# A change to a kernel

A Trainium2 kernel in raw Bass for eight cores. Each change is traced through the code before it is run; then its result is given, and at the end why.

## The inputs

From the reference program:

~~~python
kernel_name = 'mk_prb_d1_jaxref_1024_a4d800'
def setup_inputs(seed: int = 0):
    np.random.seed(seed)
    _w = jnp.asarray
    def _L0_attn_setup():
        import jax, jax.numpy as jnp
        import numpy as np
        B, S, H = (2, 8192, 1024)
        NUM_HEADS = 16
        HEAD_DIM = H // NUM_HEADS
        KERNEL = 7
        DILATION = 1
        SCALE = 1.0 / np.sqrt(HEAD_DIM)
        key = jax.random.key(seed)
        ks = jax.random.split(key, 9)
        init = 0.02
        return {'hidden_states': jax.random.normal(ks[0], (B, S, H), dtype=jnp.float32), 'w_q': jax.random.normal(ks[1], (H, H), dtype=jnp.float32) * init, 'b_q': jnp.zeros((H,), dtype=jnp.float32), 'w_k': jax.random.normal(ks[2], (H, H), dtype=jnp.float32) * init, 'b_k': jnp.zeros((H,), dtype=jnp.float32), 'w_v': jax.random.normal(ks[3], (H, H), dtype=jnp.float32) * init, 'b_v': jnp.zeros((H,), dtype=jnp.float32), 'w_o': jax.random.normal(ks[4], (H, H), dtype=jnp.float32) * init, 'b_o': jnp.zeros((H,), dtype=jnp.float32)}
    _L0_attn_in = _L0_attn_setup()
    def _L0_ffn_setup():
        import jax, jax.numpy as jnp
        import numpy as np
        EPS = 1e-05
        @jax.custom_vjp
        def ste_quantize(w):
            scale = jnp.maximum(jnp.mean(jnp.abs(w)), EPS)
            return jnp.clip(jnp.round(w / scale), -1.0, 1.0)
        def _ste_fwd(w):
            return (ste_quantize(w), None)
        def _ste_bwd(_, g):
            return (g,)
        ste_quantize.defvjp(_ste_fwd, _ste_bwd)
        key = jax.random.key(seed)
        k1, k2 = jax.random.split(key)
        x = jax.random.normal(k1, (8, 8192, 1024), dtype=jnp.float32)
        weight = jax.random.normal(k2, (1024, 1024), dtype=jnp.float32) * 0.02
        return {'x': x, 'weight': weight}
    _L0_ffn_in = _L0_ffn_setup()
    _d = {
        "L0_attn_hidden_states": _L0_attn_in["hidden_states"],
        "L0_attn_w_q": _L0_attn_in["w_q"],
        "L0_attn_b_q": _L0_attn_in["b_q"],
        "L0_attn_w_k": _L0_attn_in["w_k"],
        "L0_attn_b_k": _L0_attn_in["b_k"],
        "L0_attn_w_v": _L0_attn_in["w_v"],
        "L0_attn_b_v": _L0_attn_in["b_v"],
        "L0_attn_w_o": _L0_attn_in["w_o"],
        "L0_attn_b_o": _L0_attn_in["b_o"],
        "L0_ffn_weight": _L0_ffn_in["weight"],
    }
    _x0 = _d["L0_attn_hidden_states"]
    _d["L0_attn_hidden_states"] = jax.random.normal(jax.random.fold_in(jax.random.key(seed), 1), (2, 16384, 1024), dtype=_x0.dtype)
    del _x0
    return _d
~~~

## The kernel

This version passes the check below.

~~~python
import contextlib
import ml_dtypes
import numpy as np
import concourse.bass as bass
import concourse.mybir as mybir
from concourse.bass_utils import run_bass_kernel_spmd
F32 = mybir.dt.float32
BF16 = mybir.dt.bfloat16
AF = mybir.ActivationFunctionType
ALU = mybir.AluOpType
AX = mybir.AxisListType
H = 1024
NC = 8
OWN = 4096
BQ = 58
BK = 64
TQ = 2 * BQ
KW = 128
NW = 36
NBLK = 71
BW = 4
NB = 9
NT = OWN // 128
NXT = 33
ROWS = 128 * NXT
RING = 1536
XW = 2048
AR = 384
NEG = -1.0e30
TQB = BW * TQ
KB = TQB + 6
ROW = 64 + BQ
def n_q(b):
    return min(TQB, OWN - TQB * b)
def n_blk(w):
    return min(2, NBLK - 2 * w)
def n_k(b):
    return BQ * (min(2 * BW, NBLK - 2 * BW * b) - 1) + BK
def last_tile(b):
    return (TQB * b + n_k(b) - 1) // 128
def last_window(t):
    return (128 * t + 127) // TQ
def out_step(t):
    return last_window(t) + 1
def out_tile(s):
    return next((t for t in range(NT) if out_step(t) == s), None)
def qk_of(s):
    b, j = divmod(s + 6, BW)
    return (b, 2 * j) if 2 <= b < NB else None
def tile_steps():
    at = {}
    for i in range(NXT - 1, 7, -1):
        b = next(b for b in range(NB) if last_tile(b) >= i)
        at[i] = min(BW * b - 7, at.get(i + 1, NW) - 1)
    at[8], at[9] = 0, 1
    return at
TILE_STEP = tile_steps()
def x_tiles(s):
    return [i for i in range(8, NXT) if TILE_STEP[i] == s]
def xend():
    reads = [(TQB * b, n_k(b)) for b in range(NB)] + [(TQB * b + 3, n_q(b)) for b in range(NB)]
    reads += [(BQ * j, BK) for j in range(NBLK)] + [(128 * t + 3, 128) for t in range(NT)]
    return max(u % RING + n for u, n in reads)
XEND = xend()
def build_program():
    nc = bass.Bass("TRN2", target_bir_lowering=False)
    x_h = nc.dram_tensor("x", [ROWS, H], F32, kind="ExternalInput").ap()
    w_h = {n: nc.dram_tensor(n, [H, H], F32, kind="ExternalInput").ap() for n in ("wq", "wk", "wo", "wft")}
    w_h["wv"] = nc.dram_tensor("wv", [256, 4 * H], F32, kind="ExternalInput").ap()
    bias_h = nc.dram_tensor("bias", [128, 24], F32, kind="ExternalInput").ap()
    bo_h = nc.dram_tensor("bo", [128, H], F32, kind="ExternalInput").ap()
    id_h = nc.dram_tensor("idm", [128, 128], BF16, kind="ExternalInput").ap()
    mk_h = nc.dram_tensor("mk", [128, 3 * BK], F32, kind="ExternalInput").ap()
    out_h = nc.dram_tensor("out", [OWN, H], F32, kind="ExternalOutput").ap()
    NR = 2
    with contextlib.ExitStack() as st:
        def sb(name, cols, dt):
            return st.enter_context(nc.sbuf_tensor(name, [128, cols], dt))
        def ps(name, cols):
            return st.enter_context(nc.psum_tensor(name, [128, cols], F32))
        def sem(name):
            return st.enter_context(nc.semaphore("s_" + name))
        w_b = {n: sb(n + "_b", 8 * H, BF16) for n in ("wq", "wk", "wv", "wo", "wft")}
        xnt = sb("xnt", 8 * XW, BF16)
        qt = [sb(f"qt{k}", 8 * TQB, BF16) for k in range(2)]
        kt = [sb(f"kt{k}", 8 * KB, BF16) for k in range(2)]
        v_sb = [sb(f"v{k}", H, BF16) for k in range(2)]
        x_sb = [sb(f"x{k}", H, F32) for k in range(3)]
        xn = [sb(f"xn{k}", H, BF16) for k in range(2)]
        sm = [sb(f"sm{k}", H, F32) for k in range(2)]
        en = [sb(f"en{k}", H, BF16) for k in range(2)]
        et = [sb(f"et{k}", H, BF16) for k in range(2)]
        att = sb("att", 8 * AR, BF16)
        xr = [sb(f"xr{k}", H, F32) for k in range(NR)]
        brow = sb("brow", H, F32)
        neg = [sb(f"neg{k}", H, BF16) for k in range(2)]
        idm = sb("idm_sb", 128, BF16)
        mk = sb("mk_sb", 3 * BK, F32)
        bias = sb("bias_sb", 24, F32)
        bq8 = sb("bq8", 8, F32)
        ones = sb("ones", 128, F32)
        cst = sb("cst", 2, F32)
        bst = [sb(f"bst{k}", 12, F32) for k in range(2)]
        mv = [sb(f"mv{k}", 4, F32) for k in range(2)]
        nmx = [sb(f"nmx{k}", 16, F32) for k in range(2)]
        den = [sb(f"den{k}", 16, F32) for k in range(2)]
        rec = [sb(f"rec{k}", 16, F32) for k in range(2)]
        wab = sb("wab", 16, F32)
        p_p, p_s, p_a, p_t = ps("p_p", 1536), ps("p_s", 1024), ps("p_a", 1024), ps("p_t", 512)
        t_bank = [p_t[:, :].bitcast(BF16), p_a[:, 0:512].bitcast(BF16)]
        xnt_c = xnt[:, :].rearrange("p (c n) -> p c n", c=8, n=XW)
        wf32 = ([att[:, 0:2 * H].bitcast(F32).rearrange("p (a n) -> p a n", a=2, n=512)]
                + [xnt_c[:, 2 * k:2 * k + 2, 1024:2048].bitcast(F32) for k in range(4)]
                + [brow[:, :].rearrange("p (a n) -> p a n", a=2, n=512)]
                + [xr[k][:, :].rearrange("p (a n) -> p a n", a=2, n=512) for k in range(2)])
        x_mem = [x_sb[0], x_sb[1], x_sb[2], sm[0], sm[1]]
        x_slot = [i if i < 5 else i - 5 if i < 8 else (i - 8) % 3 for i in range(NXT)]
        x_use = [sum(x_slot[j] == x_slot[i] for j in range(i + 1)) for i in range(NXT)]
        x_prev = [max((j for j in range(i) if x_slot[j] == x_slot[i]), default=None) for i in range(NXT)]
        s_x = [sem(f"x{k}") for k in range(5)]
        s_xr = [sem(f"xr{k}") for k in range(NR)]
        s_st = [sem(f"st{k}") for k in range(NR)]
        s_wq = [sem(f"wq{c}") for c in range(8)]
        s_wk = [sem(f"wk{c}") for c in range(8)]
        s_wv = [sem(f"wv{c}") for c in range(4)]
        s_wo = [sem(f"wo{c}") for c in range(4)]
        s_wf = [sem(f"wf{k}") for k in range(8)]
        s_idm, s_bias, s_mk, s_bo = sem("idm"), sem("bias"), sem("mk"), sem("bo")
        s_cst, s_bq8, s_zero = sem("cst"), sem("bq8"), sem("zero")
        s_stat, s_mv, s_ln, s_rstd, s_xn = sem("stat"), sem("mv"), sem("ln"), sem("rstd"), sem("xn")
        s_txn, s_xnt = sem("txn"), sem("xnt")
        s_qj, s_kj, s_vj = sem("qj"), sem("kj"), sem("vj")
        s_qe, s_ke, s_ve, s_ka = sem("qe"), sem("ke"), sem("ve"), sem("ka")
        s_s, s_add, s_nmx, s_exp, s_rec, s_en = (sem("s"), sem("add"), sem("nmx"), sem("exp"),
                                                 sem("rec"), sem("en"))
        s_te, s_et, s_av, s_att, s_o, s_out, s_xrb = (sem("te"), sem("et"), sem("av"), sem("att"), sem("o"),
                                                      sem("out"), sem("xrb"))
        s_wad, s_wsum, s_wtot, s_wsc, s_wthr = (sem("wad"), sem("wsum"), sem("wtot"),
                                                sem("wsc"), sem("wthr"))
        s_wdn, s_tern, s_last = sem("wdn"), sem("tern"), sem("last")
        block = st.enter_context(nc.Block())
        def xcols(k, u, n):
            return xnt[:, k * XW + u % RING:k * XW + u % RING + n]
        def wrapped(i):
            return max(0, min(128, XEND - RING - 128 * (i % 12))) if i >= RING // 128 else 0
        def k_done(b, c):
            return (s_ka, 8 * b + c + 1) if b < 2 else (s_ke, 8 * (b - 2) + c + 1)
        order = [("q", n) for n in range(8)] + [("k", n) for n in range(8)] + [("q", n) for n in range(8, 16)]
        order += [("k", n) for n in range(8, 16)] + [("v", 0), ("v", 1)]
        for s in range(NW + 1):
            if s + 1 < NW:
                order += [("v", 2 * s + 2 + j) for j in range(n_blk(s + 1))]
            n = 8 * qk_of(s)[0] + qk_of(s)[1] if qk_of(s) else None
            if qk_of(s):
                order += [("q", n), ("k", n)]
            if out_tile(s) is not None:
                order.append(("o", 2 * out_tile(s)))
            if qk_of(s):
                order.append(("q", n + 1))
            if out_tile(s) is not None:
                order.append(("o", 2 * out_tile(s) + 1))
            if qk_of(s):
                order.append(("k", n + 1))
        bank_of = {job: 512 * (n % 3) for n, job in enumerate(order)}
        @block.sync
        def _(e):
            def x_load(i):
                if x_prev[i] is not None:
                    e.wait_ge(s_xn, x_prev[i] + 1)
                e.dma_start(x_mem[x_slot[i]][:, :], x_h[128 * i:128 * i + 128, :]).then_inc(s_x[x_slot[i]], 16)
            def xr_load(t):
                if t >= NR:
                    e.wait_ge(s_st[t % NR], 16 * (t // NR))
                e.dma_start(xr[t % NR][:, :], x_h[128 * t + 3:128 * t + 131, :]).then_inc(s_xr[t % NR], 16)
            x_load(0)
            x_load(1)
            e.dma_start(idm[:, :], id_h[:, :]).then_inc(s_idm, 16)
            x_load(2)
            x_load(3)
            e.dma_start(bias[:, :], bias_h[:, :]).then_inc(s_bias, 16)
            e.wait_ge(s_wq[4], 16)
            x_load(4)
            x_load(5)
            e.wait_ge(s_wq[7], 16)
            x_load(6)
            x_load(7)
            e.dma_start(mk[:, :], mk_h[:, :]).then_inc(s_mk, 16)
            e.wait_ge(s_wk[5], 16)
            for k in range(8):
                e.dma_start(wf32[k], w_h["wft"][128 * k:128 * k + 128, :].rearrange(
                    "p (a n) -> p a n", a=2, n=512)).then_inc(s_wf[k], 16)
            e.wait_ge(s_wv[1], 16)
            x_load(8)
            x_load(9)
            x_load(10)
            for s in range(NW):
                t = out_tile(s)
                for i in x_tiles(s):
                    if i + 3 < NXT:
                        x_load(i + 3)
                if s == 0:
                    e.wait_ge(s_tern, 8)
                    e.dma_start(brow[:, :], bo_h[:, :]).then_inc(s_bo, 16)
                    xr_load(0)
                    xr_load(1)
                if t is not None and 1 <= t and t + 1 < NT:
                    xr_load(t + 1)
            for j in range(2):
                e.wait_ge(s_out, 2 * NT - 1 + j)
                e.dma_start(out_h[128 * (NT - 1):, 512 * j:512 * j + 512],
                            xr[(NT - 1) % NR][:, 512 * j:512 * j + 512]).then_inc(s_last, 16)
            for t in range(NT - 1 - NR, NT - 1):
                e.wait_ge(s_st[t % NR], 16 * (t // NR + 1))
            e.wait_ge(s_last, 32)
        @block.gpsimd
        def _(e):
            def store(t):
                e.wait_ge(s_out, 2 * t + 2)
                e.dma_start(out_h[128 * t:128 * t + 128, :], xr[t % NR][:, :]).then_inc(s_st[t % NR], 16)
            def xr_bias(t):
                e.wait_ge(s_xr[t % NR], 16 * (t // NR + 1))
                e.tensor_tensor(xr[t % NR][:, :], xr[t % NR][:, :], brow[:, :], ALU.add).then_inc(s_xrb, 1)
            e.wait_ge(s_x[1], 16)
            for c in range(8):
                e.dma_start(w_b["wq"][:, H * c:H * c + H], w_h["wq"][128 * c:128 * c + 128, :]).then_inc(s_wq[c], 16)
            for c in range(8):
                e.dma_start(w_b["wk"][:, H * c:H * c + H], w_h["wk"][128 * c:128 * c + 128, :]).then_inc(s_wk[c], 16)
            e.wait_ge(s_wf[5], 16)
            for n in range(4):
                j, a = divmod(n, 2)
                e.dma_start(w_b["wv"][:, 4096 * j + 2048 * a:4096 * j + 2048 * a + 2048],
                            w_h["wv"][128 * j:128 * j + 128, 2048 * a:2048 * a + 2048]).then_inc(s_wv[n], 16)
            for n in range(4):
                e.dma_start(w_b["wo"][:, 2 * n * H:2 * n * H + 2 * H].rearrange("p (c n) -> p c n", c=2, n=H),
                            w_h["wo"][256 * n:256 * n + 256, :].rearrange("(c p) n -> p c n", c=2, p=128)
                            ).then_inc(s_wo[n], 16)
            e.wait_ge(s_bo, 16)
            xr_bias(0)
            for t in range(NT - 1):
                xr_bias(t + 1)
                store(t)
        @block.tensor
        def _(e):
            evicted = []
            t_free = [(s_xnt, 0), (s_xnt, 0)]
            def next_bank(job, ev, count):
                n = len(evicted)
                assert order[n] == job
                if n >= 3:
                    e.wait_ge(*evicted[n - 3])
                evicted.append((ev, count))
                return bank_of[job]
            def next_t(m, ev, count):
                if t_free[m][1]:
                    e.wait_ge(*t_free[m])
                t_free[m] = (ev, count)
                return t_bank[m]
            def xn_by_pe(i):
                e.wait_ge(s_xn, i + 1)
                if i == 0:
                    e.wait_ge(s_idm, 16)
                p = next_t(i % 2 if i < 8 else 0, s_xnt, i + 1)
                for c in range(8):
                    op = e.transpose(p[:, KW * c:KW * c + KW], xn[i % 2][:, 128 * c:128 * c + 128], idm[:, :])
                op.then_inc(s_txn, 1)
            def e_by_pe(w):
                e.wait_ge(s_en, w + 1)
                p = next_t(0, s_et, w + 1)
                for c in range(8):
                    op = e.transpose(p[:, KW * c:KW * c + KW], en[w % 2][:, KW * c:KW * c + KW], idm[:, :])
                op.then_inc(s_te, 1)
            def q_job(b, c):
                bank = next_bank(("q", 8 * b + c), s_qe, 8 * b + c + 1)
                if b == 0:
                    e.wait_ge(s_wq[c], 16)
                if c == 0:
                    e.wait_ge(s_xnt, last_tile(b) + 1)
                for k in range(8):
                    op = e.matmul(p_p[:, bank:bank + n_q(b)], w_b["wq"][:, c * H + 128 * k:c * H + 128 * k + 128],
                                  xcols(k, TQB * b + 3, n_q(b)), start=(k == 0), stop=(k == 7))
                op.then_inc(s_qj, 1)
            def k_job(b, c):
                bank = next_bank(("k", 8 * b + c), *k_done(b, c))
                if b == 0:
                    e.wait_ge(s_wk[c], 16)
                for k in range(8):
                    op = e.matmul(p_p[:, bank:bank + n_k(b)], w_b["wk"][:, c * H + 128 * k:c * H + 128 * k + 128],
                                  xcols(k, TQB * b, n_k(b)), start=(k == 0), stop=(k == 7))
                op.then_inc(s_kj, 1)
            def v_job(w, j):
                bank = next_bank(("v", 2 * w + j), s_ve, 2 * w + j + 1)
                if w == 0 and j == 0:
                    for n in range(4):
                        e.wait_ge(s_wv[n], 16)
                for k in range(8):
                    for par in range(2):
                        op = e.matmul(p_p[64 * par:64 * par + 64, bank:bank + 512], xcols(k, TQ * w + BQ * j, BK),
                                      w_b["wv"][:, 4096 * par + 512 * k:4096 * par + 512 * k + 512],
                                      start=(k == 0), stop=(k == 7))
                op.then_inc(s_vj, 1)
            def scores(w):
                b, a = divmod(w, BW)
                if a == 0:
                    e.wait_ge(s_qe, 8 * b + 8)
                    e.wait_ge(*k_done(b, 7))
                if w >= 1:
                    e.wait_ge(s_add, w)
                else:
                    e.wait_ge(s_zero, 1)
                for c in range(8):
                    for j in range(n_blk(w)):
                        for par in range(2):
                            rows = slice(64 * par, 64 * par + 64)
                            at = a * TQ + BQ * j
                            op = e.matmul(p_s[64 * j:64 * j + BQ, 512 * par + BK * c:512 * par + BK * c + BK],
                                          qt[b % 2][rows, c * TQB + at:c * TQB + at + BQ],
                                          kt[b % 2][rows, c * KB + at:c * KB + at + BK],
                                          start=True, stop=True)
                op.then_inc(s_s, 1)
            def att_v(w):
                e.wait_ge(s_et, w + 1)
                e.wait_ge(s_ve, 2 * w + n_blk(w))
                if w >= 1:
                    e.wait_ge(s_att, w)
                else:
                    e.wait_ge(s_xnt, 8)
                    e.wait_ge(s_wsc, 1)
                for c in range(8):
                    for j in range(n_blk(w)):
                        for par in range(2):
                            h = (c + 4 * par) % 8
                            rows = slice(64 * par, 64 * par + 64)
                            at = 512 * (h // 4) + TQ * (h % 4) + BQ * j
                            op = e.matmul(p_a[rows, at:at + BQ],
                                          v_sb[w % 2][rows, 512 * j + 64 * h:512 * j + 64 * h + 64],
                                          et[w % 2][rows, KW * h + 64 * j:KW * h + 64 * j + BQ],
                                          start=True, stop=True)
                op.then_inc(s_av, 1)
            def out_job(t, j):
                feed_forward(t, j)
                attention_out(t, j)
            def feed_forward(t, j):
                bank = next_bank(("o", 2 * t + j), s_out, 2 * t + j + 1)
                if t == 0 and j == 0:
                    e.wait_ge(s_tern, 8)
                for k in range(8):
                    e.matmul(p_p[:, bank:bank + 512], xcols(k, 128 * t + 3, 128),
                             w_b["wft"][:, k * H + 512 * j:k * H + 512 * j + 512], start=(k == 0), stop=False)
            def attention_out(t, j):
                bank = bank_of["o", 2 * t + j]
                if t == 0 and j == 0:
                    for n in range(4):
                        e.wait_ge(s_wo[n], 16)
                e.wait_ge(s_att, last_window(t) + 1)
                for k in range(8):
                    op = e.matmul(p_p[:, bank:bank + 512],
                                  att[:, k * AR + 128 * t % AR:k * AR + 128 * t % AR + 128],
                                  w_b["wo"][:, k * H + 512 * j:k * H + 512 * j + 512],
                                  start=False, stop=(k == 7))
                op.then_inc(s_o, 1)
            for i in range(4):
                xn_by_pe(i)
            for c in range(8):
                q_job(0, c)
            for c in range(8):
                k_job(0, c)
                if c in (2, 4, 6):
                    xn_by_pe(c // 2 + 3)
            xn_by_pe(7)
            scores(0)
            for c in range(8):
                q_job(1, c)
                if c == 1:
                    scores(1)
            for c in range(8):
                k_job(1, c)
                if c == 1:
                    e.wait_ge(s_wsum, 1)
                    e.matmul(p_a[:, 512:513], ones[:, :], wab[:, 8:9], start=True, stop=True).then_inc(s_wtot, 1)
                if c == 2:
                    scores(2)
                if c == 3:
                    e_by_pe(0)
            e_by_pe(1)
            v_job(0, 0)
            v_job(0, 1)
            for s in range(NW):
                t = out_tile(s)
                if s == NW - 1:
                    out_job(t, 0)
                    out_job(t, 1)
                    for j in range(2):
                        feed_forward(t + 1, j)
                att_v(s)
                if s == NW - 1:
                    break
                if 1 <= s and s + 2 < NW:
                    scores(s + 2)
                if s + 1 < NW:
                    for j in range(n_blk(s + 1)):
                        v_job(s + 1, j)
                if qk_of(s):
                    b, c = qk_of(s)
                    q_job(b, c)
                if 1 <= s and qk_of(s):
                    e_by_pe(s + 1)
                if qk_of(s):
                    k_job(b, c)
                if t is not None:
                    out_job(t, 0)
                if 1 <= s and not qk_of(s):
                    e_by_pe(s + 1)
                for i in x_tiles(s):
                    xn_by_pe(i)
                if qk_of(s):
                    q_job(b, c + 1)
                if t is not None:
                    out_job(t, 1)
                if qk_of(s):
                    k_job(b, c + 1)
            for j in range(2):
                attention_out(NT - 1, j)
        @block.vector
        def _(e):
            def stats(i):
                xs, bs, m = x_mem[x_slot[i]], bst[i % 2], mv[i % 2]
                e.wait_ge(s_x[x_slot[i]], 16 * x_use[i])
                for k in range(2):
                    op = e.bn_stats(bs[:, 6 * k:6 * k + 6], xs[:, 512 * k:512 * k + 512])
                op.then_inc(s_stat, 1)
                e.wait_ge(s_stat, i + 1)
                if i >= 2:
                    e.wait_ge(s_xn, i - 1)
                e.bn_aggr(m[:, 0:2], bs[:, 0:12]).then_inc(s_mv, 1)
            def normalise(i):
                m = mv[i % 2]
                e.wait_ge(s_rstd, i + 1)
                if i >= 2:
                    e.wait_ge(s_txn, i - 1)
                e.tensor_scalar(xn[i % 2][:, :], x_mem[x_slot[i]][:, :], m[:, 0:1], m[:, 3:4],
                                ALU.subtract, ALU.mult).then_inc(s_xn, 1)
            def k_evict(b, c):
                n = 8 * b + c
                bank = bank_of["k", n]
                e.wait_ge(s_kj, n + 1)
                if c == 0:
                    e.wait_ge(s_s, BW * (b - 1))
                e.tensor_scalar(kt[b % 2][:, c * KB:c * KB + n_k(b)], p_p[:, bank:bank + n_k(b)],
                                bias[:, 8 + c:9 + c], None, ALU.add).then_inc(s_ke, 1)
            def mask_max(w):
                mt = 0 if w == 0 else (2 if w == NW - 1 else 1)
                m = sm[w % 2]
                e.wait_ge(s_s, w + 1)
                if w == 0:
                    e.wait_ge(s_mk, 16)
                    e.wait_ge(s_xn, 5)
                if w >= 2:
                    e.wait_ge(s_en, w - 1)
                e.tensor_tensor(m[0:ROW, :].rearrange("p (h n) -> p h n", h=16, n=BK),
                                p_s[0:ROW, :].rearrange("p (h n) -> p h n", h=16, n=BK),
                                mk[0:ROW, BK * mt:BK * mt + BK][:, None, :].broadcast_to([ROW, 16, BK]),
                                ALU.add).then_inc(s_add, 1)
                e.wait_ge(s_add, w + 1)
                if w >= 2:
                    e.wait_ge(s_exp, w - 1)
                e.tensor_reduce(nmx[w % 2][0:ROW, :], m[0:ROW, :].rearrange("p (h n) -> p h n", h=16, n=BK),
                                AX.X, ALU.max, negate=True).then_inc(s_nmx, 1)
            def weights(w):
                e.wait_ge(s_exp, w + 1)
                e.reciprocal(rec[w % 2][0:ROW, :], den[w % 2][0:ROW, :]).then_inc(s_rec, 1)
                e.wait_ge(s_rec, w + 1)
                if w >= 2:
                    e.wait_ge(s_te, w - 1)
                else:
                    e.wait_ge(s_zero, 1)
                e.tensor_tensor(en[w % 2][0:ROW, :].rearrange("p (c r n) -> p r c n", c=8, r=2, n=BK),
                                sm[w % 2][0:ROW, :].rearrange("p (r c n) -> p r c n", c=8, r=2, n=BK),
                                rec[w % 2][0:ROW, :].rearrange("p (r c) -> p r c", c=8, r=2)[:, :, :, None]
                                .broadcast_to([ROW, 2, 8, BK]),
                                ALU.mult).then_inc(s_en, 1)
            def e_copy(w):
                e.wait_ge(s_te, w + 1)
                if w >= 2:
                    e.wait_ge(s_av, w - 1)
                e.tensor_copy(et[w % 2][:, :], t_bank[0][:, :]).then_inc(s_et, 1)
            def att_evict(w):
                first = TQ * w
                n = min(TQ, OWN - first)
                at = first % AR
                old = (first + n - 1 - AR) // 128
                e.wait_ge(s_av, w + 1)
                if old >= 0:
                    e.wait_ge(s_o, 2 * old + 2)
                to = att[:, :].rearrange("p (r c n) -> p r c n", r=2, c=4, n=AR)
                of = p_a[:, :].rearrange("p (r n) -> p r n", r=2, n=512)[:, :, 0:4 * TQ].rearrange(
                    "p r (c n) -> p r c n", c=4, n=TQ)
                bv = bias[:, 16:24].rearrange("p (r c) -> p r c", r=2, c=4)[:, :, :, None]
                m = min(n, AR - at)
                op = e.tensor_tensor(to[:, :, :, at:at + m], of[:, :, :, 0:m], bv.broadcast_to([128, 2, 4, m]), ALU.add)
                if m < n:
                    op = e.tensor_tensor(to[:, :, :, 0:n - m], of[:, :, :, m:n],
                                         bv.broadcast_to([128, 2, 4, n - m]), ALU.add)
                op.then_inc(s_att, 1)
            def out_half(t, j):
                bank = bank_of["o", 2 * t + j]
                e.wait_ge(s_o, 2 * t + 1 + j)
                e.wait_ge(s_xrb, t + 1)
                e.tensor_tensor(xr[t % NR][:, 512 * j:512 * j + 512], p_p[:, bank:bank + 512],
                                xr[t % NR][:, 512 * j:512 * j + 512], ALU.add).then_inc(s_out, 1)
            def parts(t):
                return t.rearrange("p (a n) -> p a n", a=2, n=512)
            def signs(k):
                up, dn = parts(w_b["wft"][:, k * H:(k + 1) * H]), parts(neg[k % 2][:, :])
                if k >= 2:
                    e.wait_ge(s_tern, k - 1)
                e.tensor_scalar(up, wf32[k], wab[:, 10:11], wab[:, 9:10], ALU.is_gt, ALU.mult)
                e.tensor_scalar(dn, wf32[k], wab[:, 11:12], wab[:, 9:10], ALU.is_lt, ALU.mult).then_inc(s_wdn, 1)
            def ternary(k):
                up, dn = parts(w_b["wft"][:, k * H:(k + 1) * H]), parts(neg[k % 2][:, :])
                e.wait_ge(s_wdn, k + 1)
                e.tensor_tensor(up, up, dn, ALU.subtract).then_inc(s_tern, 1)
            def wf_abs(k):
                e.wait_ge(s_wf[k], 16)
                e.tensor_reduce(wab[:, k:k + 1], wf32[k], AX.XY, ALU.add,
                                apply_absolute_value=True).then_inc(s_wad, 1)
            e.memset(cst[:, 0:1], 1e-5)
            e.memset(cst[:, 1:2], -0.5).then_inc(s_cst, 1)
            e.memset(ones[:, :], 1.0)
            e.memset(en[0][:, :], 0.0)
            e.memset(en[1][:, :], 0.0)
            e.memset(p_s[:, :], 0.0).then_inc(s_zero, 1)
            stats(0)
            stats(1)
            normalise(0)
            stats(2)
            normalise(1)
            stats(3)
            normalise(2)
            normalise(3)
            e.wait_ge(s_bias, 16)
            e.tensor_scalar_mul(bq8[:, :], bias[:, 0:8], 0.125).then_inc(s_bq8, 1)
            for i in range(4, 8):
                stats(i)
                normalise(i)
            mask_max(0)
            wf_abs(0)
            wf_abs(1)
            mask_max(1)
            for k in range(2, 6):
                wf_abs(k)
            weights(0)
            wf_abs(6)
            wf_abs(7)
            e.wait_ge(s_wad, 8)
            e.tensor_reduce(wab[:, 8:9], wab[:, 0:8], AX.X, ALU.add).then_inc(s_wsum, 1)
            e.wait_ge(s_wtot, 1)
            e.tensor_scalar(wab[:, 9:10], p_a[:, 512:513], 1.0 / (H * H), 1e-5, ALU.mult,
                            ALU.max).then_inc(s_wsc, 1)
            e.wait_ge(s_wsc, 1)
            e.tensor_scalar_mul(wab[:, 10:11], wab[:, 9:10], 0.5)
            e.tensor_scalar_mul(wab[:, 11:12], wab[:, 9:10], -0.5).then_inc(s_wthr, 1)
            e.wait_ge(s_wthr, 1)
            signs(0)
            mask_max(2)
            signs(1)
            ternary(0)
            e_copy(0)
            signs(2)
            ternary(1)
            weights(1)
            for k in range(3, 5):
                signs(k)
                ternary(k - 1)
            e_copy(1)
            signs(5)
            ternary(4)
            weights(2)
            for s in range(NW):
                t, x_now = out_tile(s), x_tiles(s)
                if s == NW - 1:
                    out_half(t, 0)
                    out_half(t, 1)
                    att_evict(s)
                    break
                att_evict(s)
                if 1 <= s and s + 2 < NW:
                    mask_max(s + 2)
                for i in x_now[:1]:
                    stats(i)
                if 1 <= s and qk_of(s):
                    e_copy(s + 1)
                if qk_of(s):
                    b, c = qk_of(s)
                    k_evict(b, c)
                for i in x_now[:1]:
                    normalise(i)
                if s == 0:
                    for k in range(6, 8):
                        signs(k)
                        ternary(k - 1)
                    ternary(7)
                if t is not None:
                    out_half(t, 0)
                if 1 <= s and not qk_of(s):
                    e_copy(s + 1)
                for i in x_now[1:]:
                    stats(i)
                    normalise(i)
                if 1 <= s and s + 2 < NW:
                    weights(s + 2)
                if t is not None:
                    out_half(t, 1)
                if qk_of(s):
                    k_evict(b, c + 1)
            out_half(NT - 1, 0)
            out_half(NT - 1, 1)
        @block.scalar
        def _(e):
            def root(i):
                m = mv[i % 2]
                e.wait_ge(s_mv, i + 1)
                e.activation(m[:, 2:3], m[:, 1:2], AF.Ln, bias=cst[:, 0:1]).then_inc(s_ln, 1)
                e.wait_ge(s_ln, i + 1)
                e.activation(m[:, 3:4], m[:, 2:3], AF.Exp, scale=cst[:, 1:2]).then_inc(s_rstd, 1)
            def xnt_copy(i):
                p = t_bank[i % 2 if i < 8 else 0][:, :].rearrange("p (c n) -> p c n", c=8, n=KW)
                at = 128 * (i % 12)
                e.wait_ge(s_txn, i + 1)
                if i == 8:
                    e.wait_ge(s_tern, 5)
                if i >= 12:
                    e.wait_ge(s_o, 2 * (i - 12) + 2)
                op = e.copy(xnt_c[:, :, at:at + 128], p)
                if wrapped(i):
                    op = e.copy(xnt_c[:, :, RING + at:RING + at + wrapped(i)], p[:, :, 0:wrapped(i)])
                op.then_inc(s_xnt, 1)
            def k_evict(b, c):
                n = 8 * b + c
                bank = bank_of["k", n]
                e.wait_ge(s_kj, n + 1)
                e.activation(kt[b][:, c * KB:c * KB + n_k(b)], p_p[:, bank:bank + n_k(b)],
                             AF.Identity, bias=bias[:, 8 + c:9 + c]).then_inc(s_ka, 1)
            def q_evict(b, c):
                n = 8 * b + c
                bank = bank_of["q", n]
                e.wait_ge(s_qj, n + 1)
                if n == 0:
                    e.wait_ge(s_bq8, 1)
                if b >= 2 and c == 0:
                    e.wait_ge(s_s, BW * (b - 1))
                e.activation(qt[b % 2][:, c * TQB:c * TQB + n_q(b)], p_p[:, bank:bank + n_q(b)],
                             AF.Identity, bias=bq8[:, c:c + 1], scale=0.125).then_inc(s_qe, 1)
            def v_evict(w, j):
                n = 2 * w + j
                bank = bank_of["v", n]
                e.wait_ge(s_vj, n + 1)
                if w >= 2:
                    e.wait_ge(s_av, w - 1)
                e.copy(v_sb[w % 2][:, 512 * j:512 * j + 512], p_p[:, bank:bank + 512]).then_inc(s_ve, 1)
            def exps(w, of):
                e.wait_ge(s_nmx, w + 1)
                if w >= 2:
                    e.wait_ge(s_rec, w - 1)
                m = sm[w % 2]
                for h in of:
                    op = e.activation(m[0:ROW, BK * h:BK * h + BK], m[0:ROW, BK * h:BK * h + BK], AF.Exp,
                                      bias=nmx[w % 2][0:ROW, h:h + 1], accum_out=den[w % 2][0:ROW, h:h + 1])
                if 15 in of:
                    op.then_inc(s_exp, 1)
            e.wait_ge(s_cst, 1)
            e.activation(wab[:, 12:13], cst[:, 0:1], AF.Ln)
            e.activation(wab[:, 13:14], cst[:, 0:1], AF.Exp)
            for i in range(4):
                root(i)
                if i >= 1:
                    xnt_copy(i - 1)
            xnt_copy(3)
            for c in range(8):
                q_evict(0, c)
            for c in range(8):
                k_evict(0, c)
                if c in (0, 1, 4, 6):
                    root((4, 5, None, None, 6, None, 7)[c])
                if c in (2, 4, 6):
                    xnt_copy(c // 2 + 3)
            xnt_copy(7)
            parts = [(w, range(h, min(h + 3, 16))) for w in range(3) for h in range(0, 16, 3)]
            for n in range(16):
                if n < 8:
                    q_evict(1, n)
                else:
                    k_evict(1, n - 8)
                exps(*parts[n])
            exps(*parts[16])
            v_evict(0, 0)
            exps(*parts[17])
            v_evict(0, 1)
            for s in range(NW):
                x_now = x_tiles(s)
                if s + 1 < NW:
                    v_evict(s + 1, 0)
                if 1 <= s and s + 2 < NW:
                    exps(s + 2, range(2))
                if s + 1 < NW and n_blk(s + 1) == 2:
                    v_evict(s + 1, 1)
                if 1 <= s and s + 2 < NW:
                    exps(s + 2, range(2, 3))
                if qk_of(s):
                    b, c = qk_of(s)
                    q_evict(b, c)
                for i in x_now[:1]:
                    root(i)
                if 1 <= s and s + 2 < NW:
                    exps(s + 2, range(3, 10))
                for i in x_now[:1]:
                    xnt_copy(i)
                for i in x_now[1:]:
                    root(i)
                    xnt_copy(i)
                if 1 <= s and s + 2 < NW:
                    exps(s + 2, range(10, 13))
                if qk_of(s):
                    q_evict(b, c + 1)
                if 1 <= s and s + 2 < NW:
                    exps(s + 2, range(13, 16))
    return nc
def make_masks(core):
    t = (np.arange(128) % 64)[:, None]
    j = np.arange(BK)[None, :]
    band = (j >= t) & (j <= t + 6)
    m = np.stack([band, band, band])
    half = NC // 2
    if core % half == 0:
        m[0][:64, :3] = False
    if core % half == half - 1:
        m[2][:64, OWN + 3 - TQ * (NW - 1):] = False
    add = np.where(m, np.float32(0.0), np.float32(NEG)).astype(np.float32)
    return np.ascontiguousarray(add.transpose(1, 0, 2).reshape(128, 3 * BK))
def kernel(L0_attn_hidden_states, L0_attn_w_q, L0_attn_b_q, L0_attn_w_k, L0_attn_b_k,
           L0_attn_w_v, L0_attn_b_v, L0_attn_w_o, L0_attn_b_o, L0_ffn_weight):
    x = np.ascontiguousarray(np.asarray(L0_attn_hidden_states, dtype=np.float32).reshape(-1, H))
    n_tok = x.shape[0]
    assert n_tok == NC * OWN
    xp = np.concatenate([np.zeros((3, H), np.float32), x,
                         np.zeros((ROWS - OWN - 3, H), np.float32)], axis=0)
    def by_columns(w):
        w = np.asarray(w, np.float32).reshape(8, 128, 8, 128)
        return np.ascontiguousarray(w.transpose(2, 1, 0, 3).reshape(H, H))
    def by_parity(w):
        w = np.asarray(w, np.float32).reshape(8, 128, 8, 2, 64)
        return np.ascontiguousarray(w.transpose(3, 1, 0, 2, 4).reshape(256, 4 * H))
    def vec(b):
        return np.asarray(b, np.float32).reshape(8, 128).T
    shared = {
        "wq": by_columns(L0_attn_w_q),
        "wk": by_columns(L0_attn_w_k),
        "wv": by_parity(L0_attn_w_v),
        "wo": np.ascontiguousarray(L0_attn_w_o, dtype=np.float32),
        "wft": np.ascontiguousarray(np.asarray(L0_ffn_weight, np.float32).T),
        "bias": np.ascontiguousarray(np.concatenate(
            [vec(L0_attn_b_q), vec(L0_attn_b_k), vec(L0_attn_b_v)], axis=1)),
        "bo": np.ascontiguousarray(np.broadcast_to(
            np.asarray(L0_attn_b_o, np.float32).reshape(1, H), (128, H))),
    }
    nc = build_program()
    in_maps = []
    for c in range(NC):
        in_maps.append({**shared, "idm": np.eye(128).astype(ml_dtypes.bfloat16), "x": np.ascontiguousarray(xp[c * OWN:c * OWN + ROWS]),
                        "mk": make_masks(c)})
    res = run_bass_kernel_spmd(nc, in_maps, core_ids=list(range(NC)))
    out = np.concatenate([r["out"] for r in res.results], axis=0)
    return out.reshape(2, n_tok // 2, H).astype(np.float32)
~~~

## The check

Each version is built for the chip and then run in the instruction-level simulator with its race detector on. The run must end, and the outputs must be finite and agree with the reference within bounds. A version can fail by a data race, a semaphore race, a deadlock, NaN or inf, wrong values, a read of memory that it has not written, or a refusal by the build. The simulator fills memory that was never written with NaN and refuses most reads of bytes that still belong to an earlier tile.

## Change 1, to the kernel above

~~~diff
--- before.py
+++ after.py
@@ -59,7 +59,7 @@
     return [i for i in range(8, NXT) if TILE_STEP[i] == s]
 def xend():
     reads = [(TQB * b, n_k(b)) for b in range(NB)] + [(TQB * b + 3, n_q(b)) for b in range(NB)]
-    reads += [(BQ * j, BK) for j in range(NBLK)] + [(128 * t + 3, 128) for t in range(NT)]
+    reads += [(TQ * w, BQ + BK) for w in range(NW)] + [(128 * t + 3, 128) for t in range(NT)]
     return max(u % RING + n for u, n in reads)
 XEND = xend()
 def build_program():
@@ -85,6 +85,7 @@
         qt = [sb(f"qt{k}", 8 * TQB, BF16) for k in range(2)]
         kt = [sb(f"kt{k}", 8 * KB, BF16) for k in range(2)]
         v_sb = [sb(f"v{k}", H, BF16) for k in range(2)]
+        xv = [sb(f"xv{k}", 8 * 3 * BK, BF16) for k in range(2)]
         x_sb = [sb(f"x{k}", H, F32) for k in range(3)]
         xn = [sb(f"xn{k}", H, BF16) for k in range(2)]
         sm = [sb(f"sm{k}", H, F32) for k in range(2)]
@@ -133,6 +134,7 @@
         s_qe, s_ke, s_ve, s_ka = sem("qe"), sem("ke"), sem("ve"), sem("ka")
         s_s, s_add, s_nmx, s_exp, s_rec, s_en = (sem("s"), sem("add"), sem("nmx"), sem("exp"),
                                                  sem("rec"), sem("en"))
+        s_xv = sem("xv")
         s_te, s_et, s_av, s_att, s_o, s_out, s_xrb = (sem("te"), sem("et"), sem("av"), sem("att"), sem("o"),
                                                       sem("out"), sem("xrb"))
         s_wad, s_wsum, s_wtot, s_wsc, s_wthr = (sem("wad"), sem("wsum"), sem("wtot"),
@@ -149,7 +151,7 @@
         order += [("k", n) for n in range(8, 16)] + [("v", 0), ("v", 1)]
         for s in range(NW + 1):
             if s + 1 < NW:
-                order += [("v", 2 * s + 2 + j) for j in range(n_blk(s + 1))]
+                order += [("v", 2 * s + 2), ("v", 2 * s + 3)]
             n = 8 * qk_of(s)[0] + qk_of(s)[1] if qk_of(s) else None
             if qk_of(s):
                 order += [("q", n), ("k", n)]
@@ -220,6 +222,16 @@
             def xr_bias(t):
                 e.wait_ge(s_xr[t % NR], 16 * (t // NR + 1))
                 e.tensor_tensor(xr[t % NR][:, :], xr[t % NR][:, :], brow[:, :], ALU.add).then_inc(s_xrb, 1)
+            def key_rows(w):
+                at = TQ * w % RING
+                one = xnt_c[:, :, at:at + BK]
+                part, chan, col = one.ap
+                to = xv[w % 2][:, :].rearrange("p (c r n) -> p c r n", c=8, r=3, n=BK)
+                e.wait_ge(s_xnt, (TQ * w + BQ + BK - 1) // 128 + 1)
+                if w >= 2:
+                    e.wait_ge(s_vj, 2 * (w - 2) + 2)
+                e.tensor_copy(to[:, :, 0:2, :], bass.AP(one.tensor, one.offset, [part, chan, [BQ, 2], col]))
+                e.tensor_copy(to[:, :, 2, :], one).then_inc(s_xv, 1)
             e.wait_ge(s_x[1], 16)
             for c in range(8):
                 e.dma_start(w_b["wq"][:, H * c:H * c + H], w_h["wq"][128 * c:128 * c + 128, :]).then_inc(s_wq[c], 16)
@@ -234,11 +246,18 @@
                 e.dma_start(w_b["wo"][:, 2 * n * H:2 * n * H + 2 * H].rearrange("p (c n) -> p c n", c=2, n=H),
                             w_h["wo"][256 * n:256 * n + 256, :].rearrange("(c p) n -> p c n", c=2, p=128)
                             ).then_inc(s_wo[n], 16)
+            for w in range(4):
+                key_rows(w)
             e.wait_ge(s_bo, 16)
             xr_bias(0)
-            for t in range(NT - 1):
-                xr_bias(t + 1)
-                store(t)
+            for s in range(NW):
+                t = out_tile(s)
+                if t is not None:
+                    xr_bias(t + 1)
+                if 2 <= s and s + 2 < NW:
+                    key_rows(s + 2)
+                if t is not None:
+                    store(t)
         @block.tensor
         def _(e):
             evicted = []
@@ -287,16 +306,18 @@
                     op = e.matmul(p_p[:, bank:bank + n_k(b)], w_b["wk"][:, c * H + 128 * k:c * H + 128 * k + 128],
                                   xcols(k, TQB * b, n_k(b)), start=(k == 0), stop=(k == 7))
                 op.then_inc(s_kj, 1)
-            def v_job(w, j):
-                bank = next_bank(("v", 2 * w + j), s_ve, 2 * w + j + 1)
-                if w == 0 and j == 0:
-                    for n in range(4):
-                        e.wait_ge(s_wv[n], 16)
+            def v_job(w, par):
+                bank = next_bank(("v", 2 * w + par), s_ve, 2 * w + par + 1)
+                if w == 0:
+                    e.wait_ge(s_wv[2 * par], 16)
+                    e.wait_ge(s_wv[2 * par + 1], 16)
+                if par == 0:
+                    e.wait_ge(s_xv, w + 1)
                 for k in range(8):
-                    for par in range(2):
-                        op = e.matmul(p_p[64 * par:64 * par + 64, bank:bank + 512], xcols(k, TQ * w + BQ * j, BK),
-                                      w_b["wv"][:, 4096 * par + 512 * k:4096 * par + 512 * k + 512],
-                                      start=(k == 0), stop=(k == 7))
+                    op = e.matmul(p_p[:, bank:bank + 512],
+                                  xv[w % 2][:, 3 * BK * k + BK * par:3 * BK * k + BK * par + 2 * BK],
+                                  w_b["wv"][:, 4096 * par + 512 * k:4096 * par + 512 * k + 512],
+                                  start=(k == 0), stop=(k == 7))
                 op.then_inc(s_vj, 1)
             def scores(w):
                 b, a = divmod(w, BW)
@@ -312,14 +333,15 @@
                         for par in range(2):
                             rows = slice(64 * par, 64 * par + 64)
                             at = a * TQ + BQ * j
-                            op = e.matmul(p_s[64 * j:64 * j + BQ, 512 * par + BK * c:512 * par + BK * c + BK],
+                            to = 512 * (par ^ j) + BK * c
+                            op = e.matmul(p_s[64 * j:64 * j + BQ, to:to + BK],
                                           qt[b % 2][rows, c * TQB + at:c * TQB + at + BQ],
                                           kt[b % 2][rows, c * KB + at:c * KB + at + BK],
                                           start=True, stop=True)
                 op.then_inc(s_s, 1)
             def att_v(w):
                 e.wait_ge(s_et, w + 1)
-                e.wait_ge(s_ve, 2 * w + n_blk(w))
+                e.wait_ge(s_ve, 2 * w + 2)
                 if w >= 1:
                     e.wait_ge(s_att, w)
                 else:
@@ -328,11 +350,11 @@
                 for c in range(8):
                     for j in range(n_blk(w)):
                         for par in range(2):
-                            h = (c + 4 * par) % 8
-                            rows = slice(64 * par, 64 * par + 64)
+                            h = (c + 4 * (par ^ j)) % 8
+                            rows = slice(64 * (par ^ j), 64 * (par ^ j) + 64)
                             at = 512 * (h // 4) + TQ * (h % 4) + BQ * j
-                            op = e.matmul(p_a[rows, at:at + BQ],
-                                          v_sb[w % 2][rows, 512 * j + 64 * h:512 * j + 64 * h + 64],
+                            op = e.matmul(p_a[64 * par:64 * par + 64, at:at + BQ],
+                                          v_sb[w % 2][rows, 512 * par + 64 * h:512 * par + 64 * h + 64],
                                           et[w % 2][rows, KW * h + 64 * j:KW * h + 64 * j + BQ],
                                           start=True, stop=True)
                 op.then_inc(s_av, 1)
@@ -397,8 +419,8 @@
                 if 1 <= s and s + 2 < NW:
                     scores(s + 2)
                 if s + 1 < NW:
-                    for j in range(n_blk(s + 1)):
-                        v_job(s + 1, j)
+                    v_job(s + 1, 0)
+                    v_job(s + 1, 1)
                 if qk_of(s):
                     b, c = qk_of(s)
                     q_job(b, c)
@@ -701,7 +723,7 @@
                     v_evict(s + 1, 0)
                 if 1 <= s and s + 2 < NW:
                     exps(s + 2, range(2))
-                if s + 1 < NW and n_blk(s + 1) == 2:
+                if s + 1 < NW:
                     v_evict(s + 1, 1)
                 if 1 <= s and s + 2 < NW:
                     exps(s + 2, range(2, 3))
~~~

### Trace

1. Hunks in order.
   - `xend` now takes 122 columns per window.
   - `xv` is added: two SBUF buffers of 8·192 bf16 columns.
   - Semaphore `s_xv` is added.
   - `order` always holds two V jobs per window.
   - `key_rows` is added on GpSimd: it reads `xnt`, writes `xv`, waits on `s_xnt` and `s_vj`, and increments `s_xv`.
   - The GpSimd loop now runs over steps.
   - `v_job(w, par)` runs one parity over both blocks.
   - `scores` places its result in half `par ^ j`.
   - `att_v` changes its rows and its `s_ve` count.
   - The PE and ACT V loops lose the `n_blk` condition.

2. Space, in bytes per partition. Weights 81920, `xnt` 32768, `qt` 14848, `kt` 15040, `v` 4096, `x` 12288, `xn` 4096, `sm` 8192, `en` 4096, `et` 4096, `att` 6144, `xr` 8192, `brow` 4096, `neg` 4096, `idm` 256, `mk` 768. Small buffers add 1224. The sum is 206216. `xv` adds 2·1536·2 = 6144, giving 212360. The Trainium skill's SBUF page leaves about 208 KiB after the descriptor scratch. The margin is about 500 bytes; rounding to 32 bytes adds about 90, and to 64 bytes about 310. It fits, tightly.

3. Operands of `key_rows`. `one` is [128, 8, 64]; the built pattern is [128, 8, 2, 64] with a step of 58 inside the row, matching `to[:, :, 0:2, :]`. Partitions come from dim 0 alone, and GpSimd touches only SBUF. The highest column is `at + 121`; at w=13, at=1508 and the read ends before 1630; at w=26, at=1480 and it ends before 1602. Both fit `XW` = 2048, and the new `xend` reads bound them.

4. Is `xnt` written before the read? w=0 waits for `s_xnt` ≥ 1, w=3 for (348+121)//128+1 = 4, w=13 for 1629//128+1 = 13 (tile 12 with its wrapped copy, since the increment is on the last copy), and w=35 for 4181//128+1 = 33 = NXT. Early windows stay below column 470, clear of the `wf32` area at 1024 and above. `s_xnt` has only ACT as producer, so the counts are unambiguous.

5. Can `xnt_copy(i)` overwrite columns that GpSimd still reads? It waits for `s_o` ≥ 2(i-12)+2. That needs `attention_out(i-12)`, which waits for `s_att` ≥ `last_window(i-12)+1`. That follows `att_v`, then `s_ve`, then `v_job`, then `e.wait_ge(s_xv, w + 1)`. The last window touching tile t starts at or below 128t+127, which is exactly `last_window(t)`. For i=24 the wrapped columns belong to windows up to 13, while tile 12 requires window 14. The chain closes this.

6. `xv` reuse. `key_rows(2)` waits for `s_vj` ≥ 2 and `key_rows(4)` for 6: both parities of window w-2 are finished. Only the second copy increments. The GPSIMD page warns that consecutive Pool instructions are no barrier between cores. Here the second copy does not read the first's output; each core takes up an instruction after finishing its share of the one before, and completion joins all eight cores with writes landed. The second increment therefore covers both.

7. Values of V. `xv` per chunk is [block 0, block 1, block 0]. Parity 0 takes columns 0:128, giving V rows 0–63 of block 0 and 64–127 of block 1. Parity 1 takes 64:192, giving block 1 then block 0. The weights at `4096 * par` are loaded by DMAs 2·par and 2·par+1, whose semaphores are awaited. In `att_v` block j of parity par must lie at row 64·(par^j): (0,0)→0, (0,1)→64, (1,0)→64, (1,1)→0, all matching.

8. Values of the probabilities. `scores` stores at 512·(par^j); `weights` maps half r to columns 64r of each chunk, so after transposition r gives `et` rows 64r. Those are the rows read. Masks ignore the head, while maxima and sums stay per column group. Output rows `64 * par` keep the old layout of `att`. The lhsT and rhs share rows, and tile (64, 0) is a legal position. At w=35 only j=0 is used; the extra block yields finite values that are not consumed, and stale `p_s` rows 64 and up were already finite.

9. PSUM conflicts between row tiles. In `scores` each bank half keeps one row tile: bank 0 partitions 0–63 always come from row 0, and bank 0 partitions 64–127 from row 64. In `att_v` with c below 4, row 0 writes bank 0 and row 64 writes bank 1. At c=3→4: (j=1, par=0) uses row 64, bank 1, partitions 0–63; then (j=1, par=1) uses row 0, bank 0, partitions 64–127; then c=4, par=0 uses row 0, bank 1, partitions 0–63. The first and third could overlap in the array, and the PSUM page says that different row tiles in one bank × quadrant collide. One matmul separates them, they lie on one engine and their bytes are disjoint. This remains a chip hazard; nothing in the code shows the race check ordering two accesses of one queue as a race.

10. Job order and counts. `order` has v(2s+2), v(2s+3), and PE issues parity 0 and 1 at the same place. ACT evicts both, so `s_ve` reaches 72 for w=35. The tail is o58, o59, o60, o61, o62, o63: o63 waits for `s_out` ≥ 61, produced by `out_half(30,0)` before `att_evict(35)`. No cycle arises there.

11. Start on GpSimd. `key_rows(0)` and `key_rows(1)` need only early tiles. `key_rows(2)` needs `v_job(0)`; `key_rows(3)` needs `s_vj` ≥ 4, that is `v_job(1)` at PE step 0, which needs `s_xv` ≥ 2. `xr_bias(0)` comes afterwards, and its first use is at step 2. Nothing on PE through step 0 waits for it.

12. Middle and end on GpSimd. At s=2: `xr_bias(1)`, `key_rows(4)` (waits `s_vj` ≥ 6, from PE step 1), `store(0)`. At s=3, `xr_bias(2)` waits for the load that needs `store(0)`, already issued. PE at step s uses `key_rows(s+1)`, from GpSimd step s-1; vector step s uses `xr_bias(t)`, also earlier. Sync's preceding `x_load` waits on `normalise` at vector step s, which needs no GpSimd work of step s. Tiles run ahead: tile 32 is placed by step 25, and `key_rows(35)` runs at s=33. Since 128 > 116, each t from 0 to 30 has its own step, so every bias and store remains.

13. Weighing. Layout, counts and waits agree. The riskiest new access is GpSimd's unsynchronised-looking read of the `xnt` ring, closed by `e.wait_ge(s_xv, w + 1)` feeding `s_o`. The tight space and the row-tile change at c=4 leave some doubt. The forecast is a pass.

Verdict before the run: it passes the check (chance of passing: 82 in 100).

### Result

The version failed with a data race.

~~~text
PsumBankConflict: PSUM bank conflict (core 0): PE WRITE(p_a) and the earlier PE WRITE(p_a) both use PSUM bank 6, partitions 0-31, and nothing orders them: the earlier instruction is PE instruction #464 and engine PE is only synchronized with PE instructions through #449. PSUM collision: two Tensor Engine matmuls from different row tiles (stationary operands at SBUF partitions 64 and 0, tiling mode 64x64) write the same PSUM bank quadrant (partitions 0-63 and 0-63) without ordering. The PE array runs different row tiles of one tiling mode concurrently; on trn2 this is NRT error 1004 (PSUM_COLLISION) at 4 or more fp32 columns per matmul and silently wrong sums at 1-2 columns.
Prior Instruction I-1038 :  PE Matmult out=[dt.float32@p_a_set+918:[[1024, 64], [1, 58]]] in=[dt.bfloat16@et0_set+66496:[[1024, 64], [1, 58]], dt.bfloat16@v0_set+65984:[[1024, 64], [1, 64]]] start_tensor_calc=True stop_tensor_calc=True tile_size=(64, 64) tile_position=(64, 0) 
Current Instruction I-1040 :  PE Matmult out=[dt.float32@p_a_set+512:[[1024, 64], [1, 58]]] in=[dt.bfloat16@et0_set+512:[[1024, 64], [1, 58]], dt.bfloat16@v0_set+256:[[1024, 64], [1, 64]]] start_tensor_calc=True stop_tensor_calc=True tile_size=(64, 64) tile_position=(0, 0) 
~~~

## Trying a fix

Step 9 of the trace found this hazard and discounted it. #464 (I-1038, row tile 64, column 918) is c=3, j=1, par=0; I-1040 (row tile 0, column 512) is c=4, j=0, par=0. In bank 0, partitions 64-127 swap row tiles too. One completion wait between c=3 and c=4 orders both.

~~~diff
--- before.py
+++ after.py
@@ -135,5 +135,5 @@
         s_s, s_add, s_nmx, s_exp, s_rec, s_en = (sem("s"), sem("add"), sem("nmx"), sem("exp"),
                                                  sem("rec"), sem("en"))
-        s_xv = sem("xv")
+        s_xv, s_avh = sem("xv"), sem("avh")
         s_te, s_et, s_av, s_att, s_o, s_out, s_xrb = (sem("te"), sem("et"), sem("av"), sem("att"), sem("o"),
                                                       sem("out"), sem("xrb"))
@@ -349,4 +349,7 @@
                     e.wait_ge(s_wsc, 1)
                 for c in range(8):
+                    if c == 4:
+                        op.then_inc(s_avh, 1)
+                        e.wait_ge(s_avh, w + 1)
                     for j in range(n_blk(w)):
                         for par in range(2):
~~~

Within each half of the c loop, every bank and partition half keeps one row tile. The last matmul of c=3 raises `s_avh`, and PE waits for it before c=4; `s_att` already separates windows, and `scores` never swaps tiles. The count is one per window, 36 in all, and the wait needs only earlier PE work, so it closes no cycle. SBUF is unchanged. Later windows of the `xv` ring and the GpSimd order remain untested, which leaves some doubt. Chance of passing: 88 in 100.

The patched version passed the check.

The run confirms that one completion wait per window satisfies the check; the patched version was not run on a chip. It cures the fault: every row-tile swap within one call of `att_v` falls at c=4, and `s_att` orders the swap back between windows. It gives up any overlap between c=3 and c=4. At w=35 `n_blk(w)` is 1, no swap occurs, and the wait there orders more than needed; it could be limited to windows of two blocks.

## Why change 1 failed

The rule comes from the Trainium skill's PSUM page: software must order writes from different row tiles of one tiling mode into one bank × quadrant. In `att_v` the kernel before the change met it through `rows`, which set both operand rows and output partitions. The chip is at risk too, since that page measured collisions on trn2; whether this exact spacing overlaps on a chip was not run.

The trace in hindsight. Step 9 went wrong in its last inference. It listed the very pair, cited the rule and granted that this "remains a chip hazard", yet expected the check not to report two accesses of one queue. It reasoned: "One matmul separates them, they lie on one engine and their bytes are disjoint."

None of the three counts as order. The PSUM page makes software synchronise row tiles, counts bank × quadrant rather than bytes, and reports collisions between two TensorE writes. The failing version has no wait inside the c loop; the patched version adds one there.

Step 13 wrote that the waits agree, which is false at c=4, where a wait was missing. It ranked the `xnt` ring as the riskiest access and left the row-tile change at c=4 as mere doubt, and so misplaced the risk. The space sum and the counts of steps 4, 10 and 12 recount correctly.

To carry over. When a change separates a row-tiled matmul's operand rows from its output partitions, or moves its output to another bank, list row tile, bank and quadrant for every loop value, including where the bank switches; for matmuls of one tiling mode, each bank × quadrant needs one row tile, or a completion wait or an explicit drain between the two.
